# A change to a kernel

A Trainium2 kernel in raw Bass. Each change is traced through the code before it is run; then its result is given, and at the end why.

## The inputs

From the reference program:

~~~python
kernel_name = 'mk_flamingo_gated_d4_seqx_r8_5a9088'
~~~

The reference program's inputs, by name, type and shape:

~~~text
x: float32 [4, 512, 128]
ctx_1024: float32 [4, 77, 128]
mask_Bx1x1xS2_bk0: bool [4, 1, 1, 77]
mask_BxSxS2_bf0: bool [4, 512, 77]
g_xattn: float32 [4]
g_ffn: float32 [4]
L0_xattn_Wq: float32 [128, 128]
L0_xattn_bq: float32 [128]
L0_xattn_Wk: float32 [128, 128]
L0_xattn_bk: float32 [128]
L0_xattn_Wv: float32 [128, 128]
L0_xattn_bv: float32 [128]
L0_xattn_Wo: float32 [128, 128]
L0_xattn_bo: float32 [128]
L0_ffn_w1s: float32 [128, 512]
L0_ffn_w2s: float32 [128, 512]
L0_ffn_w3s: float32 [512, 128]
L0_ffn_W1: float32 [8, 128, 512]
L0_ffn_W2: float32 [8, 128, 512]
L0_ffn_W3: float32 [8, 512, 128]
L0_ffn_Wg: float32 [128, 8]
L1_xattn_Wq: float32 [128, 128]
L1_xattn_Wk: float32 [128, 128]
L1_xattn_Wv: float32 [128, 128]
L1_xattn_Wo: float32 [128, 128]
L1_xattn_rel_bias: float32 [16, 32]
L1_ffn_router_DE: float32 [128, 8]
L1_ffn_w1_eDF: float32 [8, 128, 352]
L1_ffn_w3_eDF: float32 [8, 128, 352]
L1_ffn_w2_eFD: float32 [8, 352, 128]
L1_ffn_ws1_DF: float32 [128, 352]
L1_ffn_ws3_DF: float32 [128, 352]
L1_ffn_ws2_FD: float32 [352, 128]
L2_xattn_wQ_w: float32 [1024, 128]
L2_xattn_wQ_b: float32 [1024]
L2_xattn_wK_w: float32 [1024, 128]
L2_xattn_wK_b: float32 [1024]
L2_xattn_wV_w: float32 [1024, 128]
L2_xattn_wV_b: float32 [1024]
L2_xattn_wOut_w: float32 [128, 1024]
L2_xattn_wOut_b: float32 [128]
L2_ffn_W_exp: float32 [128, 512]
L2_ffn_b_exp: float32 [512]
L2_ffn_up_weights: float32 [9, 256, 2, 2]
L2_ffn_up_bias: float32 [512]
L2_ffn_down_weights: float32 [9, 256, 2, 2]
L2_ffn_W_con: float32 [512, 128]
L2_ffn_b_con: float32 [128]
L2_ffn_down_bias: float32 [128]
L3_xattn_Wq: float32 [128, 128]
L3_xattn_Wkv: float32 [256, 128]
L3_xattn_Wout: float32 [128, 128]
L3_ffn_router_w: float32 [128, 16]
L3_ffn_gate_w: float32 [16, 128, 128]
L3_ffn_up_w: float32 [16, 128, 128]
L3_ffn_down_w: float32 [16, 128, 128]
~~~

## The kernel

This version passes the check below. Parts that the changes do not touch are left out, as marked.

~~~python
import numpy as np
import concourse.bass as bass
from concourse import mybir
from contextlib import ExitStack
P = 128
B, S, SK, D = 4, 512, 77, 128
TOKENS = B * S
TILES = TOKENS // P
QT = S // P
GROUPS = TILES // 4
BK = B * SK
HG = 8
UW = HG * SK
CHUNKS = tuple(min(c, UW - P) for c in range(0, UW, P))
# ... lines 15 to 18 left out
BUCKETS = 32
# ... lines 20 to 24 left out
STAGES = 9
# ... lines 26 to 28 left out
def relative_buckets():
    rp = np.arange(DELTAS) - (S - 1)
    half = BUCKETS // 2
    exact = half // 2
    dist = np.abs(rp)
    ratio = np.log(np.maximum(dist, 1).astype(np.float32) / np.float32(exact)).astype(np.float32)
    large = exact + (ratio / np.float32(np.log(128 / exact)) * np.float32(half - exact)).astype(np.int32)
    large = np.minimum(large, half - 1)
    return (rp > 0) * half + np.where(dist < exact, dist, large)
def shape_constants():
# ... lines 39 to 46 stand in the diff
    c["earlier"] = (np.arange(P)[:, None] < np.arange(P)[None, :]).astype(np.float32)
    c["bucket_hot"] = (np.arange(BUCKETS)[:, None] == relative_buckets()[None, ::-1]).astype(np.float32)
    j = np.arange(0, 16, 2, dtype=np.float32)
    inv = (np.float32(1.0) / np.power(np.float32(10000.0), j / np.float32(16))).astype(np.float32)
    freq = np.arange(S, dtype=np.float32)[None, :] * inv[:, None]
    cos, sin = np.cos(freq).astype(np.float32), np.sin(freq).astype(np.float32)
    c["rope_cos"] = np.tile(np.concatenate([cos, cos]), (8, 1))
    c["rope_sin"] = np.tile(np.concatenate([-sin, sin]), (8, 1))
    for e in (8, 16):
        c[f"rev{e}"] = np.broadcast_to(np.arange(e, 0, -1, dtype=np.float32), (P, TILES, e)).reshape(P, TILES * e)
        c[f"step{e}"] = np.broadcast_to(np.arange(TILES, dtype=np.float32) * P, (P, e, TILES)).reshape(P, e * TILES)
        keep = np.ones((P, e, TILES), np.float32)
        keep[:, :, 0] = 0
        c[f"carry{e}"] = keep.reshape(P, e * TILES)
    c["digits"] = np.broadcast_to(np.tile(16.0 ** np.arange(4), ROUTED_TILES[3] // 4), (P, ROUTED_TILES[3]))
    n = ROUTED_TILES[0]
    c["slot8"] = np.broadcast_to(np.arange(n, dtype=np.float32)[None, :, None], (P, n, 8)).reshape(P, n * 8)
    n = CHOICE_TILES[3]
    c["slot16"] = np.broadcast_to(np.arange(n, dtype=np.float32)[None, :, None], (P, n, 16)).reshape(P, n * 16)
    return {k: np.ascontiguousarray(v, dtype=np.float32) for k, v in c.items()}
def flamingo_kernel(nc, d, out):
    f32, bf16, i32, u8 = mybir.dt.float32, mybir.dt.bfloat16, mybir.dt.int32, mybir.dt.uint8
# ... lines 69 to 71 left out
    with ctx:
        ctx.enter_context(nc.allow_non_contiguous_dma(reason="small vectors and Toeplitz rows"))
        def sb(name, cols, dt=f32, parts=P):
            return ctx.enter_context(nc.sbuf_tensor(name, [parts, cols], dt))
# ... lines 76 to 78 left out
        xn_all = sb("xn_all", TILES * D)
        region_a = sb("region_a", 9 * 1024 + 9 * 512)
        region_b = sb("region_b", 9 * 704 + 9 * 384)
        region_c = sb("region_c", 4 * 16 * SK)
        keys = sb("keys", B * 16 * SK)
        ctxT = sb("ctxT", BK)
        kT = sb("kT", BK)
        ident = sb("ident", P)
# ... lines 87 to 93 stand in the diff
        wk = sb("wk", D)
        wv = sb("wv", D)
        wo = sb("wo", D)
        wqs = sb("wqs", D)
        wks = sb("wks", D)
        cols = sb("cols", 4)
        colk2 = sb("colk2", 24)
        brow = sb("brow", 2 * D, parts=1)
# ... lines 102 to 114 left out
        qT = [sb(f"qT{s}", D) for s in range(2)]
        row_max = [sb(f"row_max{s}", HG) for s in range(4)]
        row_sum = [sb(f"row_sum{s}", HG) for s in range(4)]
        row_inv = [sb(f"row_inv{s}", HG) for s in range(4)]
        probs = [sb(f"probs{s}", UW) for s in range(2)]
# ... lines 120 to 155 left out
        psum = ctx.enter_context(nc.psum_tensor("psum", [P, 8 * BANK], f32))
        def bank(n, a=0, b=BANK, parts=P):
            return psum[0:parts, n * BANK + a:n * BANK + b]
# ... lines 159 to 162 left out
        s = {n: sem(n) for n in (
            "phase_done", "keys_in", "values_in", "queries_in", "outs_in", "buckets_in", "loaded_rest", "zeros_set", "slots_zeroed", "kv_psum", "kT_ready",
            "rel_stored", "bias_first", "bias_loaded", "reloaded", "xn_ready", "xnT_psum", "xnT_sbuf", "qT_psum",
            "qT_sbuf", "rope_step", "scores_psum", "scores_prep", "row_max_done", "scores_shifted", "probs_ready",
# ... lines 167 to 185 left out
        def exists(t, n):
            return 0 <= t < n if isinstance(t, int) else True
# ... lines 188 to 191 left out
        ATT = {l: dict(layer=l, units=1 if l == 3 else 2) for l in range(4)}
# ... lines 193 to 195 left out
        for l in range(4):
            phases.append(("keys", l, 0))
# ... lines 198 to 221 left out
        for kind, l, part in phases:
            at.append(dict(totals))
            if kind == "attention":
# ... lines 225 to 227 left out
                if l != 2:
                    for k in ("qT_psum", "qT_sbuf", "out_psum", "out_inverted", "out_scaled", "outT_psum", "outT_sbuf"):
# ... lines 230 to 235 left out
                for k in ("scores_psum", "row_max_done", "probs_ready", "probsT_psum", "probsT_sbuf"):
                    totals[k] += units
                if l < 2:
                    totals["scores_shifted"] += units
# ... lines 240 to 266 left out
            if kind == "stats" or (kind == "keys" and l != 3):
# ... lines 268 to 284 left out
        xnT_all = keys[:, 0:TILES * P]
# ... lines 286 to 291 left out
        extra = {0: region_c[:, 0:2 * UW], 1: region_a[:, 6656:6656 + 2 * UW], 2: region_c[:, 0:2 * UW]}
        P_SLOTS = {l: [probs[0][:, :], probs[1][:, :], e[:, 0:UW], e[:, UW:2 * UW]] for l, e in extra.items()}
# ... lines 294 to 300 left out
        repeated = region_r[:, 0:B * UW]
# ... lines 302 to 305 left out
        bias1_masked = [region_a[:, 512 + k * 2 * UW:512 + (k + 1) * 2 * UW] for k in range(2)]
        mask1_add = region_a[:, 512 + 4 * UW:512 + 4 * UW + BK]
# ... lines 308 to 323 left out
        key_loads = [
            (ctxT[:, :], d["ctxT"]), (wk[:, :], d["L0_xattn_Wk"]), (heads8[:, :], d["heads8"]),
            (cols[:, 1:2], d["L0_xattn_bk"].rearrange("(p a) -> p a", a=1))]
        value_loads = [(row_head[:, :], d["row_head"]), (wv[:, :], d["L0_xattn_Wv"])]
        query_loads = [
# ... lines 329 to 332 left out
            (earlier_f[:, :], d["earlier"]), (heads16[:, :], d["heads16"])]
# ... lines 334 to 390 left out
        def _(sp):
# ... lines 392 to 401 left out
            for no, (kind, l, sub) in enumerate(phases):
                z = at[no]
                if kind == "keys" and l == 0:
# ... lines 405 to 439 left out
                if kind == "keys" and l == 1:
                    sp.wait_ge(s["rel_stored"], 16)
                    for q in range(QT):
                        if q == QT - 1:
# ... lines 444 to 447 left out
                if kind == "keys" and l == 2:
# ... lines 449 to 451 left out
                    for b0, b1 in ((0, 1), (1, B)):
                        sp.wait_ge(s["vw_taken_v"], 2 * b1)
                        sp.wait_ge(s["vw_taken_a"], 2 * b1)
                        for h in range(HG):
# ... lines 456 to 502 left out
        def scores(k):
            two = psum[:, 2 * k * BANK:(2 * k + 2) * BANK].rearrange("p (a c) -> p a c", a=2)
            return two[:, :, 0:UW // 2].rearrange("p a (h k) -> p a h k", k=SK)
        def by_head(ap):
            return ap.rearrange("p (a h k) -> p a h k", a=2, k=SK)
        def over_keys(ap):
            return ap.rearrange("p (a h o) -> p a h o", a=2, o=1).to_broadcast([P, 2, HG // 2, SK])
        HD = {0: 8, 1: 8, 3: 16}
# ... lines 511 to 513 left out
        def _(pe):
            mm, tr = nc.tensor.matmul, nc.tensor.transpose
            def keys_phase(l, z):
# ... lines 517 to 520 left out
                mm(bank(0, 0, BK), wk[:, :], ctxT[:, :], start=True, stop=True).then_inc(s["kv_psum"], 1)
                if l == 0:
                    pe.wait_ge(s["values_in"], 16 * len(value_loads))
                if l == 3:
                    mm(bank(1, 0, BK), wks[:, :], ctxT[:, :], start=True, stop=True).then_inc(s["kv_psum"], 1)
                pe.wait_ge(s["repeated"], REPEATED[l] + 1)
                for b in range(B):
                    if b >= 2:
                        pe.wait_ge(s["v_taken"], V_TAKEN[l] + b - 1)
                    for c in range(NC):
                        o = 2 * BANK + (b % 2) * 2 * BANK + c * D
                        last = mm(psum[:, o:o + D], repeated[:, b * UW + CHUNKS[c]:b * UW + CHUNKS[c] + P], wv[:, :], start=True, stop=True)
                    last.then_inc(s["kv_psum"], 1)
                if l == 0:
                    pe.wait_ge(s["outs_in"], 16 * len(out_loads))
                    pe.wait_ge(s["bv_ready"], 1)
                    mm(bank(1, 0, D), qT[0][:, :], wo[:, :], start=True, stop=False)
                    mm(bank(1, 0, D), ones_row[0:1, :], brow[0:1, 0:D], start=False, stop=True).then_inc(s["rel_psum"], 1)
                if l == 0:
                    pe.wait_ge(s["buckets_in"], 16 * len(bucket_loads))
                    mm(bank(6, 0, BANK, parts=16), rel_T[:, :], bucket_hot[:, 0:BANK], start=True, stop=True).then_inc(s["rel_psum"], 1)
                    mm(bank(7, 0, DELTAS - BANK, parts=16), rel_T[:, :], bucket_hot[:, BANK:DELTAS], start=True, stop=True)\
                        .then_inc(s["rel_psum"], 1)
            def keys_phase2(z):
                for j in range(16):
# ... lines 546 to 548 left out
                    mm(bank(j % 8, 0, BK), w[:, c * P:(c + 1) * P], ctxT[:, :], start=True, stop=True).then_inc(s["kv_psum"], 1)
                for j in range(B * 4):
# ... lines 551 to 555 left out
                    for i in range(4):
                        h = 8 * (g // 2) + 2 * i + g % 2
                        rows_h = slice(64 * (h % 2), 64 * (h % 2) + 64)
                        o = bank(j % 8, i * D, (i + 1) * D, parts=SK)
                        if h == 0:
                            mm(o, ones_row[0:1, 0:SK], brow[0:1, D:2 * D], start=True, stop=False)
                        last = mm(o, vT2[rows_h, (h // 2) * BK + b * SK:(h // 2) * BK + (b + 1) * SK],
                                  woT2[rows_h, (h // 2) * P:(h // 2 + 1) * P], start=h != 0, stop=True)
                    last.then_inc(s["kv_psum"], 1)
                pe.wait_ge(s["wq_ones"], 1)
                for h in range(16):
                    rows_h = slice(64 * (h % 2), 64 * (h % 2) + 64)
                    k_h = kT2[rows_h, (h // 2) * BK:(h // 2 + 1) * BK]
# ... lines 569 to 572 left out
                    mm(bank(h % 8, 0, BK), wq2[rows_h, (h // 2) * P:(h // 2 + 1) * P], k_h, start=True, stop=True)\
                        .then_inc(s["kv_psum"], 1)
            def attention_phase(l, z):
                units = ATT[l]["units"]
                def normalised(t, k):
                    pe.wait_ge(s["xn_ready"], z["xn_ready"] + t + 1)
                    tr(bank(MIX, 0, D), xin[k][:, :], ident[:, :]).then_inc(s["xnT_psum"], 1)
                def queries(t, k):
                    if l == 2:
                        return
                    pe.wait_ge(s["xnT_sbuf"], z["xnT_sbuf"] + t + 1)
                    last = mm(bank(MIX, D, 2 * D), wq[:, :], xnT[k][:, :], start=True, stop=True)
                    if l == 3:
                        last = mm(bank(MIX, 2 * D, 3 * D), wqs[:, :], xnT[k][:, :], start=True, stop=True)
                    last.then_inc(s["qT_psum"], 1)
                def score(t, h, k, kt, first_two):
# ... lines 589 to 591 left out
                    else:
                        pe.wait_ge(s["qT_sbuf"], z["qT_sbuf"] + t + 1)
                    if not first_two:
                        read = "probs_ready" if l >= 2 else "scores_shifted"
                        pe.wait_ge(s[read], z[read] + u - 1)
                    q = (xnT if l == 2 else qT)[kt]
                    b = t // QT
                    for half in range(2):
                        o = bank(2 * k + half, 0, UW // 2)
# ... lines 601 to 606 stand in the diff
                    pe.wait_ge(s[ready], z[ready] + u + 1)
                    if not very_first:
                        pe.wait_ge(s["probsT_sbuf"], z["probsT_sbuf"] + u)
                    for i, c in enumerate(CHUNKS):
                        last = tr(psum[:, TRANSPOSED + i * P:TRANSPOSED + (i + 1) * P], P_SLOTS[l][k][:, c:c + P], ident[:, :])
                    last.then_inc(s["probsT_psum"], 1)
                def attend(t, h, k, first_tile):
                    u = t * units + h
                    pe.wait_ge(s["probsT_sbuf"], z["probsT_sbuf"] + u + 1)
                    b = t // QT
                    if h == 0 and not first_tile:
                        if l == 2:
                            pe.wait_ge(s["x_new"], z["x_new"] + t)
                        else:
                            pe.wait_ge(s["out_scaled"], z["out_scaled"] + t)
                    if l == 2 and h == 0 and t in (0, QT):
                        pe.wait_ge(s["vw_rest" if t else "vw_first"], 16 * 12)
                    for i in range(NC):
                        pT = probsT[k][:, i * P:(i + 1) * P]
                        if l == 2:
                            last = mm(bank(OUT, 0, D), pT, vw[:, ds(b * (2 * NC * D) + (h * NC + i) * D, D)],
                                      start=h == 0 and i == 0, stop=h == 1 and i == NC - 1)
                        else:
                            w = HG * (HD[l] + 1)
                            last = mm(bank(OUT, h * w, (h + 1) * w), pT, values[l][:, ds(b * (units * NC * w) + (h * NC + i) * w, w)],
                                      start=i == 0, stop=i == NC - 1)
                    if h == units - 1:
                        last.then_inc(s["proj_psum" if l == 2 else "out_psum"], 1)
                def out_transpose(t, k):
                    pe.wait_ge(s["out_scaled"], z["out_scaled"] + t + 1)
                    tr(bank(MIX, 3 * D, 4 * D) if l == 3 else bank(MIX, 2 * D, 3 * D), out_n[k][:, :], ident[:, :]).then_inc(s["outT_psum"], 1)
                def project(t):
                    pe.wait_ge(s["outT_sbuf"], z["outT_sbuf"] + t + 1)
                    o = bank(OUT, 256, 256 + D) if l == 3 else bank(MIX, 0, D)
                    if l == 3:
                        pe.wait_ge(s["out_scaled"], z["out_scaled"] + (t + 2 if exists(t + 1, TILES) else t + 1))
                    mm(o, outT[:, :], wo[:, :], start=True, stop=True).then_inc(s["proj_psum"], 1)
                def new_x_read(t):
                    if l != 2 and exists(t, TILES):
                        pe.wait_ge(s["x_new"], z["x_new"] + t + 1)
                def queries_read(t):
                    if l != 2:
                        pe.wait_ge(s["qT_sbuf"], z["qT_sbuf"] + t + 1)
                for t in range(2):
                    normalised(t, t)
                    queries(t, t)
                    if l == 2:
                        pe.wait_ge(s["xnT_sbuf"], z["xnT_sbuf"] + t + 1)
                    queries_read(t)
                if l == 3:
# ... lines 657 to 666 stand in the diff
                        start = isinstance(t, int) and t == 0
                        if l == 3:
                            transpose_probs(t, 0, k, start)
                            if exists(t + 2, TILES):
                                queries(t + 2, k)
                            if exists(t - 1, TILES):
                                if exists(t - 3, TILES):
                                    new_x_read(t - 3)
                                attend(t - 1, 0, 1 - k, isinstance(t, int) and t == 1)
                            if exists(t - 2, TILES):
                                if exists(t + 2, TILES):
                                    queries_read(t + 2)
                                out_transpose(t - 2, k)
                            if exists(t + 2, TILES):
                                score(t + 2, 0, k, k, False)
                            if exists(t + 3, TILES):
                                if exists(t - 2, TILES):
                                    pe.wait_ge(s["outT_sbuf"], z["outT_sbuf"] + t - 1)
                                else:
                                    queries_read(t + 2)
# ... lines 687 to 692 stand in the diff
                            if exists(t + 2, TILES):
                                if exists(t - 2, TILES):
                                    new_x_read(t - 2)
                                normalised(t + 2, k)
                            if exists(t - 1, TILES):
                                attend(t - 1, 1, 1, False)
                            if exists(t + 2, TILES):
                                queries(t + 2, k)
# ... lines 701 to 703 left out
                            if l != 2 and exists(t - 1, TILES):
                                if exists(t + 2, TILES):
                                    queries_read(t + 2)
                                else:
                                    new_x_read(t - 2)
                                out_transpose(t - 1, 1 - k)
                            attend(t, 0, 0, start)
                            if l != 2 and exists(t - 1, TILES):
                                project(t - 1)
# ... lines 713 to 717 left out
                if l == 3:
                    new_x_read(last - 2)
                    attend(last, 0, 1, False)
                    for t in (last - 1, last):
                        out_transpose(t, t % 2)
                        if t == last:
                            new_x_read(last - 1)
                        project(t)
                else:
                    attend(last, 1, 1, False)
                    if l != 2:
                        new_x_read(last - 1)
                        out_transpose(last, 1)
                        project(last)
            def router_phase(l, z):
# ... lines 733 to 743 left out
                for t in range(TILES):
                    pe.wait_ge(s["xnT_sbuf"], z["xnT_sbuf"] + t // 4 + 1)
                    mm(logits_at(l)[:, t * E:(t + 1) * E], xnT_all[:, t * P:(t + 1) * P], router_w[:, 0:E], start=True, stop=True)\
# ... lines 747 to 750 left out
                for c in range(CHOICES[l]):
                    pe.wait_ge(s["hots_ready"], HOTS[l] + c + 1)
                    mm(ranks_at(l, c, False), earlier[:, :], r_bf[c][:, 0:TILES * E], start=True, stop=True)
                    mm(ranks_at(l, c, True), ones_bf[:, :], r_bf[c][:, 0:TILES * E], start=True, stop=True)\
# ... lines 755 to 759 left out
            def shared_steps(kind, part, l, z):
# ... lines 761 to 764 left out
                def up(g, c):
# ... lines 766 to 770 left out
                    if kind == "dense":
                        last = mm(bank(j % 2), up_fold[:, c0:c0 + cn], tokens, start=True, stop=True)
                    else:
                        at_w = E * 2 * F + c0
                        mm(bank(j % 2, parts=cn), up_w[l][:, at_w:at_w + cn], tokens, start=True, stop=True)
                        last = mm(bank(2 + j % 2, parts=cn), up_w[l][:, at_w + F:at_w + F + cn], tokens, start=True, stop=True)
                    last.then_inc(s["up_psum"], 1)
                def down(g):
# ... lines 779 to 782 left out
                    for i in range(4):
                        o = bank(6 + n % 2, i * D, (i + 1) * D)
                        for c, (c0, cn) in enumerate(cs):
# ... lines 786 to 788 left out
                            last = mm(o, hidT_all[0:cn, h:h + P], w, start=c == 0, stop=c == C - 1)
# ... lines 790 to 800 left out
            def routed_phase(l, z):
# ... lines 802 to 805 left out
                def normalised(t, k, first):
                    pe.wait_ge(xin_loaded[k], 16 * (z["xin_pairs"] + (t - k) // 2 + 1) if isinstance(t, int)
                               else 16 * (z["xin_pairs"] + 1) + (t - k) * 8)
                    if not first:
                        pe.wait_ge(s["xnT_sbuf"], z["xnT_sbuf"] + t)
                    for i in range(U):
                        last = tr(bank(7, i * D, (i + 1) * D), x_in[k][:, i * D:(i + 1) * D], ident[:, :])
                    last.then_inc(s["xnT_psum"], 1)
                def up(t, k, first_two):
# ... lines 815 to 818 left out
                    for i in range(U):
                        for w in range(2):
                            for c, (c0, cn) in enumerate(chunks(F)):
                                last = mm(bank(2 * w + k, (i * C + c) * P, (i * C + c + 1) * P, parts=cn),
                                          up_now[k][:, (2 * i + w) * F + c0:(2 * i + w) * F + c0 + cn], x_T[k][:, i * D:(i + 1) * D], start=True, stop=True)
                    last.then_inc(s["up_psum"], 1)
                def down(t, k, es, first):
# ... lines 826 to 828 left out
                    for i, e in enumerate(es):
                        for c, (c0, cn) in enumerate(chunks(F)):
                            last = mm(bank(6, i * D, (i + 1) * D), hid[k][0:cn, (i * C + c) * P:(i * C + c + 1) * P],
                                      down_w[l][0:cn, ds(e * (C * D) + c * D, D)], start=c == 0, stop=c == C - 1)
                    last.then_inc(s["y_psum"], 1)
                normalised(0, 0, True)
                normalised(1, 1, False)
                up(0, 0, True)
                def body(i):
                    start = isinstance(i, int) and i == 0
                    for k in range(2):
                        t = 2 * i + k
                        es = experts_of(pe, l, t)
                        if exists(t + 2, n):
                            normalised(t + 2, k, False)
# ... lines 844 to 847 left out
            for no, (kind, l, sub) in enumerate(phases):
                z = at[no]
                if kind == "keys":
                    keys_phase(l, KV[l])
                elif kind == "attention":
                    attention_phase(l, z)
                elif kind == "router":
                    router_phase(l, z)
                elif kind in ("shared", "dense"):
                    shared_phase(kind, sub, l, z)
                elif kind == "routed":
                    routed_phase(l, z)
                elif kind == "stats":
# ... lines 861 to 866 left out
        def _(act):
# ... lines 868 to 872 left out
            def keys_phase(l, z):
                if l == 2:
# ... lines 875 to 880 left out
                    for h in range(1, 16, 2):
                        act.wait_ge(s["kv_psum"], z["kv_psum"] + 32 + h + 1)
                        run(keys[:, :].rearrange("p (b h k) -> p b h k", b=B, k=SK)[:, :, h, :],
# ... lines 884 to 887 left out
                run(repeated.rearrange("p (b h k) -> p b h k", b=B, k=SK),
                    ctxT[:, :].rearrange("p (b h k) -> p b h k", b=B, h=1).to_broadcast([P, B, HG, SK]), ACT.Copy).then_inc(s["repeated"], 1)
                hd = HD[l]
                if l == 0:
                    act.wait_ge(s["values_in"], 16 * len(value_loads))
                v = values[l][:, 0:B * ATT[l]["units"] * NC * HG * (hd + 1)].rearrange("p (b c h w) -> p b c h w", b=B, h=HG, w=hd + 1)
                for b in range(B):
# ... lines 895 to 901 stand in the diff
                if l == 0:
                    act.wait_ge(s["rel_psum"], 3)
                    act.wait_ge(s["queries_in"], 16 * len(query_loads))
                    run(tanh_g[:, :], gates_in[:, :], ACT.Tanh).then_inc(s["tanh_ready"], 1)
                    run(rel_by_delta[:, 0:BANK], bank(6, 0, BANK, parts=16), ACT.Copy).then_inc(s["rel_evac"], 1)
                    run(rel_by_delta[:, BANK:DELTAS], bank(7, 0, DELTAS - BANK, parts=16), ACT.Copy).then_inc(s["rel_evac"], 1)
            def attention_phase(l, z):
                units = ATT[l]["units"]
                def normalised(t, k):
                    act.wait_ge(s["xnT_psum"], z["xnT_psum"] + t + 1)
                    run(xnT[k][:, :], bank(MIX, 0, D), ACT.Copy).then_inc(s["xnT_sbuf"], 1)
                def queries(t, k):
                    if l in (2, 3):
                        return
                    act.wait_ge(s["qT_psum"], z["qT_psum"] + t + 1)
                    if l == 0:
                        run(qT[k][:, :], bank(MIX, D, 2 * D), ACT.Identity, bias=cols[:, 0:1]).then_inc(s["qT_sbuf"], 1)
                    else:
                        run(qT[k][:, :], bank(MIX, D, 2 * D), ACT.Copy).then_inc(s["qT_sbuf"], 1)
                def exps(t, h, k):
                    if l < 2:
                        act.wait_ge(s["scores_shifted"], z["scores_shifted"] + t * units + h + 1)
                        run(P_SLOTS[l][k], P_SLOTS[l][k], ACT.Exp).then_inc(s["probs_ready"], 1)
                        return
                    act.wait_ge(s["row_max_done"], z["row_max_done"] + t * units + h + 1)
                    if not (isinstance(t, int) and t < 2):
                        act.wait_ge(s["probsT_psum"], z["probsT_psum"] + t * units + h - len(P_SLOTS[l]) + 1)
                    for i in range(HG):
                        sums = {"accum_out": row_sum[k][:, i:i + 1]} if l == 2 else {}
                        last = run(P_SLOTS[l][k][:, i * SK:(i + 1) * SK], bank(2 * (k % 2) + i // 4, (i % 4) * SK, (i % 4 + 1) * SK), ACT.Exp,
                                   bias=row_max[k][:, i:i + 1], **sums)
                    last.then_inc(s["probs_ready"], 1)
                def probs_copy(t, h, k):
                    act.wait_ge(s["probsT_psum"], z["probsT_psum"] + t * units + h + 1)
                    run(probsT[k][:, :], psum[:, TRANSPOSED:TRANSPOSED + TW], ACT.Copy).then_inc(s["probsT_sbuf"], 1)
                def out_copy(t):
                    act.wait_ge(s["outT_psum"], z["outT_psum"] + t + 1)
                    run(outT[:, :], bank(MIX, 3 * D, 4 * D) if l == 3 else bank(MIX, 2 * D, 3 * D), ACT.Copy).then_inc(s["outT_sbuf"], 1)
                for t in range(2):
                    normalised(t, t)
                    queries(t, t)
                if l == 3:
                    normalised(2, 0)
                exps(0, 0, 0)
                if l != 3:
                    exps(0, 1, 1)
                def body(i):
                    for k in range(2):
                        t = 2 * i + k
                        if l == 3:
                            probs_copy(t, 0, k)
                            if exists(t + 1, TILES):
                                exps(t + 1, 0, 1 - k)
                            if exists(t - 2, TILES):
# ... lines 956 to 961 stand in the diff
                                normalised(t + 2, k)
                            if exists(t + 1, TILES):
                                exps(t + 1, 0, 2 - 2 * k)
                            if exists(t + 2, TILES):
                                queries(t + 2, k)
                            probs_copy(t, 1, 1)
                            if l != 2 and exists(t - 1, TILES):
                                out_copy(t - 1)
                            if exists(t + 1, TILES):
                                exps(t + 1, 1, 3 - 2 * k)
                for i in range(TILES // 2):
                    body(i)
                if l == 3:
                    out_copy(TILES - 2)
                if l != 2:
                    out_copy(TILES - 1)
# ... lines 978 to 1009 left out
            def routed_phase(l, z):
# ... lines 1011 to 1013 left out
                def normalised(t, k):
                    act.wait_ge(s["xnT_psum"], z["xnT_psum"] + t + 1)
                    run(x_T[k][:, :], bank(7, 0, U * D), ACT.Copy).then_inc(s["xnT_sbuf"], 1)
# ... lines 1017 to 1026 left out
                normalised(0, 0)
                normalised(1, 1)
                activate(0, 0)
                def body(i):
                    for k in range(2):
                        t = 2 * i + k
                        if exists(t + 2, n):
                            normalised(t + 2, k)
# ... lines 1035 to 1038 left out
            for no, (kind, l, sub) in enumerate(phases):
                z = at[no]
                if kind == "keys":
                    keys_phase(l, KV[l])
                elif kind == "attention":
                    attention_phase(l, z)
                elif kind == "router":
                    router_phase(l, z)
                elif kind in ("shared", "dense"):
                    shared_phase(kind, sub, l, z)
                elif kind == "routed":
                    routed_phase(l, z)
                elif kind == "stats":
# ... lines 1052 to 1056 left out
        def _(dve):
# ... lines 1058 to 1103 left out
            def keys_phase(l, z):
                if l == 2:
# ... lines 1106 to 1118 left out
                    for h in range(0, 16, 2):
                        dve.wait_ge(s["kv_psum"], z["kv_psum"] + 32 + h + 1)
                        nc.vector.tensor_scalar(keys[:, :].rearrange("p (b h k) -> p b h k", b=B, k=SK)[:, :, h, :],
# ... lines 1122 to 1127 left out
                if l == 0:
                    dve.wait_ge(s["outs_in"], 16 * len(out_loads))
                    copy(qT[0][:, :], cols[:, 2:3].to_broadcast([P, D])).then_inc(s["bv_ready"], 1)
# ... lines 1131 to 1136 left out
                elif l == 1:
                    link(copy(kT[:, :], bank(0, 0, BK)))
                else:
                    rot = hid[0][:, 0:BK].rearrange("p (b k) -> p b k", k=SK)
                    k3 = kT[:, :].rearrange("p (b k) -> p b k", k=SK)
                    for table, n, o in ((rope_cos, 0, k3), (rope_sin, 1, rot)):
                        c = table[:, 0:SK].rearrange("p (b k) -> p b k", b=1).to_broadcast([P, B, SK])
                        last = tt(o, bank(n, 0, BK).rearrange("p (b k) -> p b k", k=SK), c, ALU.mult)
                    link(last)
# ... lines 1146 to 1152 stand in the diff
                       sel[:, :].rearrange("p (h k) -> p h k", k=1).to_broadcast([P, n, SK]), ALU.mult)
                units, hd = ATT[l]["units"], HD[l]
                w = hd + 1
                v = values[l][:, 0:B * units * NC * HG * w].rearrange("p (b u c h w) -> p b u c h w", b=B, u=units, c=NC, w=w)
                for b in range(B):
                    if b % 2 == 0:
                        key_blocks(b // 2)
                    dve.wait_ge(s["kv_psum"], z["kv_psum"] + (2 if l == 3 else 1) + b + 1)
                    o = 2 * BANK + (b % 2) * 2 * BANK
                    from_v = psum[:, o:o + NC * D].rearrange("p (c u h w) -> p u c h w", c=NC, u=units, w=hd)
                    for u in range(units):
                        last = tt(v[:, b, u, :, :, 0:hd], from_v[:, u], row_head[:, :].rearrange("p (c h w) -> p c h w", c=NC, w=1)
                                  .to_broadcast([P, NC, HG, hd]), ALU.mult)
# ... lines 1166 to 1170 left out
            def attention_phase(l, z):
                units = ATT[l]["units"]
                def normalised(t, k, first_two):
                    if not first_two:
                        dve.wait_ge(s["xnT_psum"], z["xnT_psum"] + t - 1)
                    normalise(t, k, width=D - 1 if l == 2 else D).then_inc(s["xn_ready"], 1)
                def shift(t, h, p, first_ones):
                    u = t * units + h
                    k = p % 2
                    place = P_SLOTS[l][p]
                    dve.wait_ge(s["scores_psum"], z["scores_psum"] + u + 1)
                    src = scores(k)
                    if l == 2:
                        if h == 0:
                            dve.wait_ge(s["mask2_copied"], z["mask2_copied"] + t + 1)
                        m = mask2_tile[p // 2][:, :].rearrange("p (a h k) -> p a h k", a=1, h=1).to_broadcast([P, 2, HG // 2, SK])
                        c = masked2[:, :].rearrange("p (a h k) -> p a h k", a=1, h=1).to_broadcast([P, 2, HG // 2, SK])
                        step_over(4 + p)
                        nc.vector.copy_predicated(src, m, c).then_inc(s["scores_prep"], 1)
                        dve.wait_ge(s["scores_prep"], z["scores_prep"] + u + 1)
                    if l >= 2:
                        nc.vector.tensor_reduce(row_max[p][:, :].rearrange("p (a h) -> p a h", a=2), src, AX.X, ALU.max, negate=True)\
                            .then_inc(s["row_max_done"], 1)
                        return
                    if not first_ones:
                        dve.wait_ge(s["probsT_psum"], z["probsT_psum"] + u - len(P_SLOTS[l]) + 1)
                    if l == 1:
                        if h == 0:
                            dve.wait_ge(s["bias_masked"], z["bias_masked"] + t + 1)
                        tt(by_head(place), src, by_head(bias1_masked[t % 2][:, h * UW:(h + 1) * UW]), ALU.add)\
                            .then_inc(s["scores_prep"], 1)
                        dve.wait_ge(s["scores_prep"], z["scores_prep"] + u + 1)
                        src = by_head(place)
                    nc.vector.reduce_max(row_max[p][:, :].rearrange("p (a h) -> p a h", a=2), src, AX.X).then_inc(s["row_max_done"], 1)
                    dve.wait_ge(s["row_max_done"], z["row_max_done"] + u + 1)
                    tt(by_head(place), src, over_keys(row_max[p][:, :]), ALU.subtract).then_inc(s["scores_shifted"], 1)
# ... lines 1207 to 1210 left out
                def rotate(t, k):
                    dve.wait_ge(s["qT_psum"], z["qT_psum"] + t + 1)
                    at_q = ds((t % QT) * P, P)
# ... lines 1214 to 1216 left out
                    tt(qT[k][:, :], ropeA, ropeB, ALU.add).then_inc(s["qT_sbuf"], 1)
                def scale_out(t, k):
                    if l == 2:
                        return
                    w = HD[l] + 1
                    o = bank(OUT, 0, units * HG * w).rearrange("p (h w) -> p h w", w=w)
                    dve.wait_ge(s["out_psum"], z["out_psum"] + t + 1)
                    inv = out_inv[k][:, 0:units * HG].rearrange("p (h o) -> p h o", o=1)
                    nc.vector.reciprocal(inv, o[:, :, w - 1:w]).then_inc(s["out_inverted"], 1)
                    dve.wait_ge(s["out_inverted"], z["out_inverted"] + t + 1)
                    tt(out_n[k][:, :].rearrange("p (h w) -> p h w", w=w - 1), o[:, :, 0:w - 1],
                       inv.to_broadcast([P, units * HG, w - 1]), ALU.mult).then_inc(s["out_scaled"], 1)
                def new_x(t, k):
                    dve.wait_ge(s["proj_psum"], z["proj_psum"] + t + 1)
                    y = bank(OUT, 256, 256 + D) if l == 3 else bank(OUT if l == 2 else MIX, 0, D)
                    if l == 0:
                        dve.wait_ge(s["x_biased"], z["x_biased"] + t + 1)
                    update_x(t, k, y, l, z)
                for t in range(2):
                    normalised(t, t, True)
                    if l == 3:
                        rotate(t, t)
                normalised(2, 0, False)
                shift(0, 0, 0, True)
                if l != 3:
                    shift(0, 1, 1, True)
                if l == 2:
                    invert_sums(0, 0, 0)
                def body(i):
                    for k in range(2):
                        t = 2 * i + k
                        early = isinstance(t, int)
                        if l == 3:
                            if exists(t + 1, TILES):
                                shift(t + 1, 0, 1 - k, early and t == 0)
                            if exists(t - 3, TILES):
                                new_x(t - 3, 1 - k)
                            if exists(t + 2, TILES):
                                rotate(t + 2, k)
                            if exists(t - 1, TILES):
# ... lines 1257 to 1262 stand in the diff
                            if exists(t + 1, TILES):
                                shift(t + 1, 0, 2 - 2 * k, early and t == 0)
                            if l == 2:
                                invert_sums(t, 1, 2 * k + 1)
                            if exists(t - 1, TILES):
                                scale_out(t - 1, 1 - k)
                                if l == 2:
                                    new_x(t - 1, 1 - k)
                            if exists(t + 3, TILES):
                                normalised(t + 3, 1 - k, False)
                            if exists(t + 1, TILES):
                                shift(t + 1, 1, 3 - 2 * k, early and t == 0)
# ... lines 1275 to 1278 left out
                if l == 3:
                    new_x(TILES - 3, 1)
                elif l != 2:
                    new_x(TILES - 2, 0)
                scale_out(TILES - 1, 1)
                if l == 3:
                    new_x(TILES - 2, 0)
                new_x(TILES - 1, 1)
# ... lines 1287 to 1378 left out
            def shared_phase(kind, part, l, z):
# ... lines 1380 to 1382 left out
                def new_x(g):
                    n = g - groups[0]
                    dve.wait_ge(s["y_psum"], z["y_psum"] + n + 1)
                    x_group = x[:, g * 512:(g + 1) * 512]
                    if kind == "dense":
                        dve.wait_ge(s["x_biased"], TILES + g + 1)
                    nc.vector.scalar_tensor_tensor(x_group, bank(6 + n % 2), tanh_g[:, 4 + l:5 + l], x_group, ALU.mult, ALU.add)\
                        .then_inc(s["x_new"], 1)
                    if kind == "dense":
                        dve.wait_ge(s["x_new"], z["x_new"] + n + 1)
                        for t in range(4 * g, 4 * g + 4):
                            tile_stats(t, t % 2, z["stats_done"] + t)
                def add_routed(g):
# ... lines 1396 to 1398 left out
                    cols_g = slice(g * 512, (g + 1) * 512)
# ... lines 1400 to 1402 left out
                for g in groups:
                    for c, (c0, cn) in enumerate(cs):
# ... lines 1405 to 1411 left out
                        if c == 2 and n >= 1:
                            new_x(g - 1)
                        if kind == "shared" and part == 1 and n == 1 and c < 2:
                            add_routed(c)
                new_x(groups[-1])
# ... lines 1417 to 1440 left out
            def combine_phase(l):
                for g in range(GROUPS):
                    cols_g = slice(g * 512, (g + 1) * 512)
                    dve.wait_ge(gathered[g], 64 * 4)
                    for buf, w in ((xn_all, "w1"), (keys, "w2")):
# ... lines 1446 to 1451 left out
            for no, (kind, l, sub) in enumerate(phases):
# ... lines 1453 to 1455 left out
                elif kind == "keys":
# ... lines 1457 to 1459 left out
                elif kind == "attention":
                    attention_phase(l, z)
                elif kind == "router":
                    router_phase(l, z)
                elif kind in ("shared", "dense"):
                    shared_phase(kind, sub, l, z)
                elif kind == "routed":
                    routed_phase(l, z)
                elif kind == "combine":
# ... lines 1469 to 1471 left out
        def _(pool):
# ... lines 1473 to 1483 left out
            def butterfly(src, dst_last, other, temps, weights, w_sb, rows_, stages, transposed):
# ... lines 1485 to 1489 left out
                for n, stage in enumerate(stages):
# ... lines 1491 to 1497 left out
                    def half(buf, which):
# ... lines 1499 to 1505 left out
                    for a in range(2):
                        tt(temp(0), half(i, 0), weight(a, 0), ALU.mult)
                        link(tt(temp(1), half(i, 1), weight(a, 1), ALU.mult))
                        link(tt(half(o, a), temp(0), temp(1), ALU.add))
            up_bias = region_b[:, 8000:8512]
            def up_butterfly():
# ... lines 1512 to 1523 left out
                def half_stage(n, a):
# ... lines 1525 to 1534 left out
                    def half(buf, which):
# ... lines 1536 to 1541 left out
                    tt(temp(0), half(i, 0), weight(0), ALU.mult)
# ... lines 1543 to 1557 left out
            for no, (kind, l, sub) in enumerate(phases):
# ... lines 1559 to 1571 left out
                elif kind == "attention" and l == 0:
# ... lines 1573 to 1576 left out
                    halves, early, spread = 2 * STAGES, 2, 13
# ... lines 1578 to 1595 left out
                elif kind == "attention" and l == 1:
                    for t in range(TILES):
                        if t < 2:
                            pool.wait_ge(s["bias_loaded" if t else "bias_first"], 16 * (QT - 1) if t else 16)
# ... lines 1600 to 1701 left out
~~~

## The check

Each version is built for the chip and then run in the instruction-level simulator with its race detector on. The run must end, and the outputs must be finite and agree with the reference within bounds. A version can fail by a data race, a semaphore race, a deadlock, NaN or inf, wrong values, a read of memory that it has not written, or a refusal by the build. The simulator fills memory that was never written with NaN and refuses most reads of bytes that still belong to an earlier tile.

## Change 1, to the kernel above

~~~diff
--- before.py
+++ after.py
@@ -39,8 +39,7 @@
     c = {}
     c["ident"] = np.eye(P, dtype=np.float32)
     for name, hd in (("heads8", 8), ("heads16", 16)):
-        n = P // hd
-        c[name] = (np.arange(P)[:, None] // hd == np.arange(n)[None, :]).astype(np.float32)
+        c[name] = (np.arange(P)[:, None] // hd % HG == np.arange(HG)[None, :]).astype(np.float32)
     row = np.arange(P)[:, None] + np.array(CHUNKS)[None, :]
     seen = np.array([0] + [c + P for c in CHUNKS[:-1]])[None, :]
     c["row_head"] = ((row[:, :, None] // SK == np.arange(HG)) & (row >= seen)[:, :, None]).astype(np.float32).reshape(P, NC * HG)
@@ -87,7 +86,7 @@
         earlier = sb("earlier", P, bf16)
         ones_bf = sb("ones_bf", P, bf16)
         ones_row = sb("ones_row", P, parts=1)
-        heads8 = sb("heads8", 16)
+        heads8 = sb("heads8", HG)
         heads16 = sb("heads16", 8)
         row_head = sb("row_head", NC * HG)
         wq = sb("wq", D)
@@ -601,6 +600,18 @@
                         at_k = b * (units * UW) + h * UW + half * (UW // 2)
                         last = mm(o, q[:, :], keys[:, at_k:at_k + UW // 2], start=True, stop=True)
                     last.then_inc(s["scores_psum"], 1)
+                def scores_of_both(t):
+                    pe.wait_ge(s["qT_sbuf"], z["qT_sbuf"] + t + 1)
+                    if t:
+                        pe.wait_ge(s["scores_shifted"], z["scores_shifted"] + 2 * t)
+                    at_k = t // QT * UW
+                    for half in range(2):
+                        for h in range(2):
+                            rows_h = slice(64 * h, 64 * h + 64)
+                            last = mm(bank(2 * h + half, 0, UW // 2), qT[t % 2][rows_h, :],
+                                      keys[rows_h, at_k + half * (UW // 2):at_k + (half + 1) * (UW // 2)], start=True, stop=True)
+                            if half:
+                                last.then_inc(s["scores_psum"], 1)
                 def transpose_probs(t, h, k, very_first):
                     u = t * units + h
                     ready = "probs_scaled" if l == 2 else "probs_ready"
@@ -657,10 +668,12 @@
                     normalised(2, 0)
                     score(0, 0, 0, 0, True)
                     score(1, 0, 1, 1, True)
-                else:
+                elif l == 2:
                     score(0, 0, 0, 0, True)
                     score(0, 1, 1, 0, True)
                     score(1, 0, 0, 1, False)
+                else:
+                    scores_of_both(0)
                 def body(i):
                     for k in range(2):
                         t = 2 * i + k
@@ -687,6 +700,27 @@
                                 normalised(t + 3, 1 - k)
                             if exists(t - 2, TILES):
                                 project(t - 2)
+                        elif l < 2:
+                            transpose_probs(t, 0, 2 * k, start)
+                            if exists(t - 1, TILES):
+                                attend(t - 1, 1, 1, False)
+                            if exists(t + 2, TILES):
+                                new_x_read(t - 2)
+                                normalised(t + 2, k)
+                            if exists(t + 1, TILES):
+                                scores_of_both(t + 1)
+                            if exists(t + 2, TILES):
+                                queries(t + 2, k)
+                            transpose_probs(t, 1, 2 * k + 1, False)
+                            if exists(t - 1, TILES):
+                                if exists(t + 2, TILES):
+                                    queries_read(t + 2)
+                                else:
+                                    new_x_read(t - 2)
+                                out_transpose(t - 1, 1 - k)
+                            attend(t, 0, 0, start)
+                            if exists(t - 1, TILES):
+                                project(t - 1)
                         else:
                             p = 2 * k
                             transpose_probs(t, 0, p, start)
@@ -895,7 +929,7 @@
                     run(v[:, b, :, :, hd].rearrange("p (u c) h -> p u c h", c=NC),
                         row_head[:, :].rearrange("p (u c h) -> p u c h", u=1, h=HG).to_broadcast([P, ATT[l]["units"], NC, HG]), ACT.Copy)
                 act.wait_ge(s["kT_ready"], REPEATED[l] + 1)
-                n, sel = (8, heads16) if l == 3 else (16, heads8)
+                n, sel = HG, heads16 if l == 3 else heads8
                 for h in range(n):
                     run(keys[:, 0:B * n * SK].rearrange("p (b h k) -> p b h k", b=B, k=SK)[:, B // 2:, h, :],
                         kT[:, B // 2 * SK:].rearrange("p (b k) -> p b k", k=SK), ACT.Copy, scale=sel[:, h:h + 1])
@@ -956,6 +990,17 @@
                                 out_copy(t - 2)
                             if exists(t + 3, TILES):
                                 normalised(t + 3, 1 - k)
+                        elif l < 2:
+                            probs_copy(t, 0, 0)
+                            if exists(t + 2, TILES):
+                                normalised(t + 2, k)
+                                queries(t + 2, k)
+                            probs_copy(t, 1, 1)
+                            if exists(t - 1, TILES):
+                                out_copy(t - 1)
+                            if exists(t + 1, TILES):
+                                exps(t + 1, 0, 2 - 2 * k)
+                                exps(t + 1, 1, 3 - 2 * k)
                         else:
                             probs_copy(t, 0, 0)
                             if exists(t + 2, TILES):
@@ -1146,7 +1191,7 @@
                     link(tt(kT[:, :], kT[:, :], hid[0][:, 0:BK], ALU.add))
                     link(nc.vector.tensor_scalar(kT[:, :], kT[:, :], 0.25, None, ALU.mult))
                 nc.vector.memset(stepped[:, 0:1], 0.0).then_inc(s["kT_ready"], 1)
-                n, sel = (8, heads16) if l == 3 else (16, heads8)
+                n, sel = HG, heads16 if l == 3 else heads8
                 def key_blocks(b):
                     tt(keys[:, b * n * SK:(b + 1) * n * SK].rearrange("p (h k) -> p h k", k=SK),
                        kT[:, b * SK:(b + 1) * SK].rearrange("p (h k) -> p h k", h=1).to_broadcast([P, n, SK]),
@@ -1257,6 +1302,16 @@
                                 scale_out(t - 1, 1 - k)
                             if exists(t + 3, TILES):
                                 normalised(t + 3, 1 - k, False)
+                        elif l < 2:
+                            if exists(t - 2, TILES):
+                                new_x(t - 2, k)
+                            if exists(t + 3, TILES):
+                                normalised(t + 3, 1 - k, False)
+                            if exists(t - 1, TILES):
+                                scale_out(t - 1, 1 - k)
+                            if exists(t + 1, TILES):
+                                shift(t + 1, 0, 2 - 2 * k, early and t == 0)
+                                shift(t + 1, 1, 3 - 2 * k, early and t == 0)
                         else:
                             if l != 2 and exists(t - 2, TILES):
                                 new_x(t - 2, k)
~~~

### Trace

1. The diff, in order:
   - `shape_constants`: `heads8` and `heads16` become `[P, HG]`, with `% HG` folded in.
   - SBUF `heads8` shrinks from 16 to 8 columns.
   - PE gains `scores_of_both`, which writes banks 0 to 3, reads `qT[t % 2]` and `keys`, waits on `qT_sbuf` and `scores_shifted`, and increments `scores_psum`.
   - The PE prologue for layers 0 and 1 makes one call to it, and PE gets a new body branch for `l < 2`.
   - ACT and DVE build `n = HG` key blocks instead of 16.
   - ACT and DVE get new `l < 2` bodies.

2. Constants. `heads16` is p // 16 % 8 with values 0..7, so it is unchanged. `heads8` is p // 8 % 8, so partition 8j and partition 64+8j both select block j. `n, sel = HG, heads16 if l == 3 else heads8` parses as (HG, conditional), so n = 8 in each case. `sel` rearranges to [P, 8, 1], which broadcasts to [P, 8, 77]. The ACT loop reads `sel[:, h:h + 1]` for h in 0..7, inside the tile. The DMA `(heads8[:, :], d["heads8"])` has 8 columns on both sides. No printed line reads columns 8 to 15; other uses may lie in omitted lines.

3. Key layout. DVE writes batches 0 and 1 at b * 616, covering columns 0..1231. ACT writes `[:, B // 2:, h, :]` of `keys[:, 0:2464]`, columns 1232..2463. The reader uses `t // QT * UW`: t=0 gives 0, t=7 gives 616, t=15 gives 1848, ending at 2464. Every column is written. On rows 64h..64h+63, block j keeps head 8h+j and the other rows of that half are zero, so a 64-row contraction gives head 8h+j. The old unit h, block j, selected the same head, and the `values` layout agrees.

4. Operands. `qT[t % 2][rows_h, :]` is [64, 128] and the moving operand is [64, 308]. Both start at partition 0 or 64, as row tiling requires by the Trainium skill (TensorE, packing small matmuls). The output is 308 fp32 columns, within one bank.

5. Can two row tiles meet in one bank? The issue order is h0 to bank 0, h1 to bank 2, h0 to bank 1, h1 to bank 3. Adjacent matmuls with different rows never share a bank. The same TensorE page states that MATMULs complete in program order, so the increment on bank 1 covers bank 0, and the one on bank 3 covers bank 2. When DVE sees the first increment it reads banks 0 and 1 while PE may still write bank 3: a different bank.

6. Score counts. Tile t produces values 2t+1 and 2t+2 of `scores_psum`. `shift(t,h)` waits for `+ u + 1` with u = 2t+h. These agree with `totals[k] += units`. Overwriting banks 0 to 3 waits for `scores_shifted` at 2t: t=1 needs 2, both shifts of tile 0; t=15 needs 30. Layer 1's earlier read by `scores_prep` precedes its shift. Closed.

7. Probability slots. The prologue uses 0 and 1. Body t=0 shifts tile 1 into 2 and 3; body t=1 shifts tile 2 into 0 and 1. PE transposes `2 * k` and `2 * k + 1`, matching. Tile 2, u=4, waits for `probsT_psum` ≥ 1, and u=5 for ≥ 2: exactly the former readers of slots 0 and 1.

8. MIX bank at the first trips. The prologue reads the queries of tiles 0 and 1. Body 0 writes `normalised(2)`, then `queries(2)`, and there is no `queries_read(2)` because tile -1 does not exist. Body 1 writes `normalised(3)` into the same bank. Could ACT still be reading the queries of tile 2? ACT runs `queries(2)` before `probs_copy(0,1)`, which raises `probsT_sbuf` to 2. PE's `transpose_probs(1,0)` waits for `z + 2` before `normalised(3)`. The Trainium skill's PSUM page calls ScalarE a strict FIFO, and the increment sits on the later copy, so the earlier read is behind it. The dropped early score is thereby covered.

9. MIX in a middle trip, t=5. `new_x_read(3)` requires `x_new` 4, so DVE has finished y of tile 3. `project(3)` had already waited for `outT_sbuf` 4. `normalised(7)` writes; `queries(7)` waits for `xnT_sbuf` 8. `out_transpose(4)` follows `queries_read(7)`. `project(4)` waits for `outT_sbuf` 5. At t=14 and 15 the else branch waits for `new_x_read(12)` and `new_x_read(13)`; the tail waits for `new_x_read(14)` before the last transpose. At t=0, `new_x_read(-2)` is harmless since `exists` is false inside.

10. Buffers reused. `qT[k]` for t+2 is written after `queries(t+2)` on PE, which follows both score pairs of tile t. `probsT[0]` is rewritten after transpose (t,0), later than `attend(t-1,0)`; `probsT[1]` after transpose (t,1), later than `attend(t-1,1)`. `outT` is rewritten after `out_transpose(t-1)`, later than `project(t-2)`. `out_n` is rewritten after `attend(t-1,1)`, later than `out_transpose(t-3)`. `xin[1-k]` waits for `xnT_psum` at t+2, the reader of tile t+1.

11. OUT bank. `attend(t,0)` waits for `out_scaled` t, so DVE has left tile t-1. `attend(t,1)` in the next body writes another column range; its `start` clears bits, not the finished data of unit 0.

12. Deadlock. DVE body t: `new_x(t-2)` needs project of PE body t-1; `normalised(t+3)` needs PE `normalised(t+1)`, also body t-1; `scale_out(t-1)` needs `attend(t-1,1)`, early in PE body t, fed by exps from ACT body t-1. Then the shifts need `scores_of_both(t+1)`, whose waits were met by shifts of body t-1 and `new_x(t-2)`. ACT's `queries(t+2)` follows those scores; `probs_copy(t,1)` needs exps(t,1) from the previous body; `out_copy` needs `scale_out(t-1)`, placed before the shifts on DVE. PE's `queries_read(t+2)` needs ACT's query copy, which precedes `probs_copy(t,1)`. No cycle; the t=15 trip drops only the t+1 items.

13. Pool in layer 1. `shift(t+1,0)` waits for `bias_masked` t+2 and both shifts of a tile remain in order, so `scores_prep` counts the same. Pool's own waits are in omitted lines; the order of units on DVE is still 0, 1, 2, so those counts keep their meaning.

14. Weighing. No printed fault survives. The riskiest new access is `normalised(3)` into MIX in body 1, closed by `pe.wait_ge(s["probsT_sbuf"], z["probsT_sbuf"] + u)`. The residual risk is an unseen use of the 16-column `heads8`. The forecast is that the version passes.

Verdict before the run: it passes the check (chance of passing: 88 in 100).

### Result

The version passed the check. It also gave the right result on a Trainium2 chip.

## Why change 1 passed

A near version failed with a data race:

~~~text
PsumBankConflict: PSUM bank conflict (core 0): Activation READ(psum) and the earlier PE WRITE(psum) both use PSUM bank 7, partitions 0-31, and nothing orders them: the earlier instruction is PE instruction #75 and engine Activation is only synchronized with PE instructions through #74.
Prior Instruction I-600 :  PE Matmult wait:S[out_scaled]>=1 out=[dt.float32@psum_set+3840:[[4096, 128], [1, 128]]] in=[dt.float32@ident_set:[[128, 128], [1, 128]], dt.float32@out_n0_set:[[128, 128], [1, 128]]] start_tensor_calc=True stop_tensor_calc=True is_transpose=True tile_size=(128, 128) tile_position=(0, 0)  update:S[outT_psum]++1
[cut]
~~~

From that version to this one:

~~~diff
--- before.py
+++ after.py
@@ -705,18 +705,20 @@
                             if exists(t - 1, TILES):
                                 attend(t - 1, 1, 1, False)
-                            if exists(t + 1, TILES):
-                                scores_of_both(t + 1)
-                            transpose_probs(t, 1, 2 * k + 1, False)
                             if exists(t + 2, TILES):
                                 new_x_read(t - 2)
                                 normalised(t + 2, k)
+                            if exists(t + 1, TILES):
+                                scores_of_both(t + 1)
+                            if exists(t + 2, TILES):
+                                queries(t + 2, k)
+                            transpose_probs(t, 1, 2 * k + 1, False)
                             if exists(t - 1, TILES):
+                                if exists(t + 2, TILES):
+                                    queries_read(t + 2)
+                                else:
+                                    new_x_read(t - 2)
                                 out_transpose(t - 1, 1 - k)
                             attend(t, 0, 0, start)
-                            if exists(t + 2, TILES):
-                                queries(t + 2, k)
                             if exists(t - 1, TILES):
-                                if not exists(t + 2, TILES):
-                                    new_x_read(t - 2)
                                 project(t - 1)
                         else:
@@ -991,14 +993,12 @@
                         elif l < 2:
                             probs_copy(t, 0, 0)
-                            probs_copy(t, 1, 1)
                             if exists(t + 2, TILES):
                                 normalised(t + 2, k)
+                                queries(t + 2, k)
+                            probs_copy(t, 1, 1)
                             if exists(t - 1, TILES):
                                 out_copy(t - 1)
                             if exists(t + 1, TILES):
                                 exps(t + 1, 0, 2 - 2 * k)
-                            if exists(t + 2, TILES):
-                                queries(t + 2, k)
-                            if exists(t + 1, TILES):
                                 exps(t + 1, 1, 3 - 2 * k)
                         else:
~~~

The tight place is the MIX bank in the new `l < 2` bodies. `normalised`, `queries`, `out_transpose` and `project` all write it, and ACT or DVE must finish reading it between writes.

At t=1 PE runs `normalised(3)`, and `queries(3)` waits for `xnT_sbuf` 4, so ACT has copied that transpose out. `queries_read(t + 2)` then waits for `qT_sbuf` 4, so the query copy is done too. Only then does `out_transpose(0)` write. At t=14 and 15 `new_x_read(t - 2)` stands there instead, against DVE's read of the projection.

The near version issued `normalised(3)` and `out_transpose(0)` back to back, with only `out_scaled` between, which says nothing of ACT's read of `normalised(3)`. Its message fits: I-600 reads `out_n0`, waits for `out_scaled` ≥ 1 and writes at 3840 = 7·512 + 256, in bank 7. ACT was synchronised only through PE #74, likely `normalised(3)`, so its read is likely the copy into `xnT[1]`. The columns may differ; the rule is per bank × quadrant, from the Trainium skill's PSUM page and the message.

ACT's order had to move as well: `queries(t + 2, k)` now precedes `probs_copy(t, 1, 1)` and `out_copy`, matching PE.

The trace in hindsight. Step 9 decided it: `queries(7)` waits for `xnT_sbuf` 8 and `out_transpose(4)` follows `queries_read(7)`, the order the near version lacked.

Step 12, false: "fed by exps from ACT body t-1". `attend(t-1,1)` takes `probs_copy(t-1,1)` of ACT body t-1, whose exps ran in body t-2; those of body t-1 feed tile t.

Step 12, false: "whose waits were met by shifts of body t-1 and new_x(t-2)". `scores_of_both(t+1)` waits for `scores_shifted`, met by those shifts, and for `qT_sbuf` t+2, met by ACT's `queries(t+1)` in body t-1. The wait that `new_x(t-2)` meets is that of `new_x_read(t-2)`, before `normalised(t+2)`.

Step 12, false: "drops only the t+1 items". At t=15 the t+2 and t+3 items go as well.

Step 14 ranked `normalised(3)` as riskiest; the near run broke at `out_transpose(0)`.

Steps 2 and 13 left omitted lines open (other uses of `heads8`, Pool's waits). The pass settles both for the checked run. The first `scores_of_both(0)` was not tested against the keys phase.

To carry over. When reordering matmuls and transposes that share one PSUM bank, check for each adjacent pair of PE writes, where another engine reads the first without waiting for the second, that a wait proves that read is finished. A wait on the second write's operand does not prove that, unless the operand comes from that read or from work ordered behind it.
